# A change to a kernel

A Trainium2 kernel in raw Bass. Each change is traced through the code before it is run; then its result is given, and at the end why.

## The inputs

The reference program's inputs, by name, type and shape:

~~~text
x: float32 [2500, 512]
src: int32 [40000]
dst: int32 [40000]
L0_gnn_W: float32 [512, 512]
L0_gnn_b_w: float32 [512]
L0_gnn_a: float32 [1024]
L0_gnn_b_a: float32 []
L0_ffn_Wg: float32 [512, 8]
L0_ffn_bg: float32 [8]
L0_ffn_W1: float32 [8, 512, 256]
L0_ffn_b1: float32 [8, 256]
L0_ffn_W2: float32 [8, 256, 512]
L0_ffn_b2: float32 [8, 512]
~~~

## The kernel

This version passes the check below. Parts that the changes do not touch are left out, as marked.

~~~python
from contextlib import ExitStack
import concourse.bass as bass
from concourse import mybir
P = 128
F32 = mybir.dt.float32
F32R = mybir.dt.float32r
BF16 = mybir.dt.bfloat16
I32 = mybir.dt.int32
I16 = mybir.dt.int16
ALU = mybir.AluOpType
ACT = mybir.ActivationFunctionType
AX = mybir.AxisListType
# ... lines 13 to 15 left out
def gnn_moe_kernel(nc, E, x, x_cols, src, dst, dst_groups, gnn_W, gnn_b_w, gnn_a, gnn_b_a, Wg, bg, W1, b1, W2, b2, out):
    N, D = x.shape
    KT = D // P
    NT = -(-N // P)
    LAST = N - (NT - 1) * P
    NTN = NT * P
# ... lines 22 to 24 left out
    U = 4
    NG = -(-CH // GC)
    GC_LAST = CH - GC * (NG - 1)
    NGR = -(-NG // RING) * RING
    SR = U
    BACK = 2
    HD = D // 2
    HALF = HD + 1
# ... lines 33 to 38 stand in the diff
    ITEMS = 2 * NT
    TILES = (2 * N + NX * (P - 1)) // P
    ROUNDS = -(-TILES // 4)
    ROUNDS_MIN = -(-(-(-2 * N // P)) // 4)
    YR = 4
# ... lines 44 to 50 stand in the diff
        def sem(name):
            return ctx.enter_context(nc.semaphore(name))
        rden = sb("rden", [P, NT], F32)
        ident = sb("ident", [P, P], F32)
        stats = sb("stats", [P, 2, 2, 6], F32)
        mv = sb("mv", [P, 2, 2, 2], F32)
        std = sb("std", [P, 2, 2], F32)
        rstd = sb("rstd", [P, 2, 2], F32)
        shift = sb("shift", [P, 2, 2], F32)
# ... lines 60 to 65 stand in the diff
            for k in shape[1:]:
                n *= k
            return -(-n * (2 if dt in (BF16, I16) else 4) // 32) * 32
        def sg(name, shape, dt, into=None):
            top[0] += size(shape, dt)
            return (into or ctx).enter_context(nc.sbuf_tensor(name, shape, dt))
        def reach(name, end, into=None):
            if end > top[0]:
                sg(name, [P, (end - top[0]) // 4], F32, into)
            assert top[0] <= end
        first = ctx.enter_context(ExitStack())
        acc = sg("acc", [P, NT + 1, 2, HALF], F32, first)
        x_all = sg("x_all", [P, NT, D], F32, first)
        ring = top[0]
        layer = ctx.enter_context(ExitStack())
        sg("two_slots", [P, 2 * GC, ROW], F32, layer)
# ... lines 82 to 87 stand in the diff
        rows = sg("rows", [P, RING, GC, ROW], F32, first)
        assert layer_end <= top[0]
        before = top[0]
        E1 = sg("E1", [P, 3, GC, P], F32, first)
        E2x = sg("E2x", [P, 3, GC, P], F32, first)
        Wt = sg("Wt", [P, 3, GC, P], F32, first)
        S = sg("S", [P, SR + 1, GC, P], F32, first)
        after = top[0]
# ... lines 96 to 105 left out
        win_n = sg("win_n", [1, 3, NG], F32, first)
        zero_r = sg("zero_r", [1, NG], F32, first)
        win_w = sg("win_w", [1, 2, NGR + BACK], F32, first)
        s_dot = sg("s_dot", [P, 2, 2, 2], F32, first)
        s_dst = sg("s_dst", [P, NT], F32, first)
        cst2 = sg("cst2", [P, 2], F32, first)
        first.close()
# ... lines 113 to 120 stand in the diff
        bw_b = sg("bw_b", [P, D], F32, layer)
        assert top[0] <= after
        layer.close()
        top[0] = 0
        W2_hi = sg("W2_hi", [P, NX, HF, D], F32R)
        xg = sg("xg", [P, YR, D], F32)
        reach("gap1", size(acc.shape, F32))
        layer = ctx.enter_context(ExitStack())
        hot_r = sg("hot_r", [P, ITEMS, P], BF16, layer)
        reach("y_and_y_b", size(acc.shape, F32) + size([P, YR + 2, D], F32), layer)
        hot_v = sg("hot_v", [P, 2, ITEMS, TILES], BF16, layer)
        reach("hidden", size(acc.shape, F32) + size([P, YR + 8, D], F32), layer)
        hot_p = sg("hot_p", [P, 3, ITEMS, TILES], BF16, layer)
        hot_t = sg("hot_t", [P, ITEMS, TILES], BF16, layer)
        layer.close()
        hot_end, top[0] = top[0], size(acc.shape, F32)
        y = sg("y", [P, YR, D], F32)
        y_b = sg("y_b", [P, 2, D], F32)
        xgT = sg("xgT", [P, 2, KT * P], F32)
# ... lines 140 to 143 left out
        assert hot_end <= top[0]
        minus_i = sg("minus_i", [P, P], F32R)
        W1_e = sg("W1_e", [P, NX, KT, F], F32)
        W2_e = sg("W2_e", [P, NX, HF, D], F32)
# ... lines 148 to 156 left out
        layer = ctx.enter_context(ExitStack())
        second = top[0]
        xn2 = sg("xn2", [P, 2, 2, D], F32, layer)
        xnT = sg("xnT", [P, 2, KT, 2, P], F32, layer)
        layer.close()
        top[0] = second
        b2_b = sg("b2_b", [P, NX, D], F32)
        logT = sg("logT", [NX, 2, 2 * P], F32)
        Wg_sb = sg("Wg_sb", [P, KT, NX], F32)
# ... lines 166 to 199 left out
        begun = sg("begun", [1, 4 * ROUNDS, NX], F32)
        first_tile = sg("first_tile", [1, 4 * ROUNDS], F32)
        turn = sg("turn", [1, YR], I32)
        adds_i = sg("adds_i", [1, 4 * ROUNDS, YR], I32)
        adds_f = sg("adds_f", [1, 4 * ROUNDS, YR], F32)
        place_i = sg("place_i", [1, YR], I32)
        pair = [ctx.enter_context(nc.psum_tensor(f"ps{i}", [P, 2, 512], F32)) for i in range(4)]
# ... lines 207 to 213 stand in the diff
        ps_E2, ps_id = ps[6].rearrange("p (c n) -> p c n", c=GC), ps[7][:, 0:3 * HP]
        ps_logT = [ps[6], ps[7]]
        ps_logit, ps_sum, ps_inv, ps_share = ps[4], ps[5], ps[6], ps[7]
        ps_lo = [ps[2], ps[3]]
        ps_x, ps_hT, ps_hid, ps_y = ps[0], ps[1], [ps[2], ps[3]], [ps[4], ps[5]]
        def halves(ap):
            return ap.rearrange("p (a d) -> p a d", a=2)
        def x_of(t):
# ... lines 222 to 236 stand in the diff
        st_row = [[sem(f"st_row{s}{j}") for j in range(2)] for s in range(2)]
        got = [sem(f"got{r}") for r in range(RING)]
        exp_ok, id_ok = sem("exp_ok"), sem("id_ok")
        max_ok = [sem("max_ok0"), sem("max_ok1")]
        S_ok, agg_ok = sem("S_ok"), sem("agg_ok")
        xexp_ok, xmax_ok, xS_ok, xagg_ok = (sem(n) for n in ("xexp_ok", "xmax_ok", "xS_ok", "xagg_ok"))
        acc_ok, added, xadded, odd_ok = sem("acc_ok"), sem("added"), sem("xadded"), sem("odd_ok")
        st_xn = [[sem(f"st_xn_{s}{j}") for j in range(2)] for s in range(2)]
        ld_b = sem("ld_b")
        ld_late, ld_W1 = sem("ld_late"), sem("ld_W1")
        ld_W2 = [sem(f"ld_W2_{e}") for e in range(NX)]
        W2_hi_ok, W2_lo_ps, W2_lo_ok, hidT_lo = sem("W2_hi_ok"), sem("W2_lo_ps"), sem("W2_lo_ok"), sem("hidT_lo")
        minus_ok = sem("minus_ok")
        x1_ok, stats2_ok, aggr2_ok, std2_ok, rstd2_ok, xn2_ok = (sem(n) for n in (
            "x1_ok", "stats2_ok", "aggr2_ok", "std2_ok", "rstd2_ok", "xn2_ok"))
        xnT_ps, xnT_ok, logT_ps, logT_ok, logit_ps = (sem(n) for n in (
            "xnT_ps", "xnT_ok", "logT_ps", "logT_ok", "logit_ps"))
        shift_ok, exp2_ok, cnt_ok, cnt_ps = sem("shift_ok"), sem("exp2_ok"), sem("cnt_ok"), sem("cnt_ps")
        hot_v_ok, hot_ok, hot_p_ok = sem("hot_v_ok"), sem("hot_ok"), sem("hot_p_ok")
        inv_ps, share_ps, src_ok, routed = sem("inv_ps"), sem("share_ps"), sem("src_ok"), sem("routed")
        consts_ok, share_ok = sem("consts_ok"), sem("share_ok")
        st_x1 = sem("st_x1")
        gi_ok, si_ok = sem("gi_ok"), sem("si_ok")
        got_x = [sem(f"got_x{r}") for r in range(YR)]
        put_y = [sem(f"put_y{r}") for r in range(YR)]
# ... lines 262 to 268 stand in the diff
            return nc.s_assert_within(eng.snap(reg), 0, NX - 1,
                                      skip_runtime_bounds_check_because="the table's words are built so")
        def over_steps(eng, step):
            for u in range(4):
                step(u, u % 2)
            with eng.Fori(2, NT // 4 - 1) as i:
                for s in range(2):
                    step(2 * i + s, s)
            for u in range(NT // 2 - 2, NT // 2 + 2):
                step(u, u % 2)
        def over_tiles(eng, regs, step):
            def some(i, n, at):
                if regs:
                    experts(eng, regs[0:n + 1], i)
                for k in range(n):
                    step(at + k, i + k, regs[k + 1] if regs else None, regs[k] if regs else None,
# ... lines 285 to 287 left out
            n_rounds = rounds_in(eng)
            with eng.Fori(2, n_rounds) as b:
                some(4 * b, 4, 4)
            if regs:
                experts(eng, regs[0:3], 4 * n_rounds)
            for k in range(2):
                step(k, 4 * n_rounds + k, regs[k + 1] if regs else None, regs[k] if regs else None,
                     (False, k == 0, True))
            return n_rounds
        def slot_count(m, r):
            return 16 * (m // YR) + 16 if isinstance(m, int) else 4 * (m - r % YR) + 16
# ... lines 299 to 304 left out
        def window_words(eng, regs, i, back=0, each=RING):
            eng.load(regs, window[0:1, bass.ds(each * i + BACK - back, len(regs))])
# ... lines 307 to 310 left out
            return field(word, 0, 63, NW - 1)
        def extra_in(word):
            return field(word, 6, 31, NT - 1)
        def before_in(word):
            return field(word, 11, 4095, NG * NT)
        def window_of(value):
            return nc.s_assert_within(value, 0, NW - 1, skip_runtime_bounds_check_because="a window of the nodes")
# ... lines 318 to 366 stand in the diff
            sp.wait_ge(win_ok, 2)
            sp.wait_ge(row_ok, NT)
            sp.wait_ge(s_ok, NT // 2)
            def store_xn(u, s):
                for j in range(2):
                    sp.wait_ge(xn2_ok, 2 * u + j + 1)
                    sp.dma_start(xn_table[bass.ds((2 * u + j) * P, P), :], xn2[:, s, j, :]).then_inc(st_xn[s][j], 16)
            def load_W1(e):
                sp.dma_start(W1_e[:, bass.ds(e, 1), :, :].rearrange("p e k f -> p (e k) f"),
                             W1.rearrange("e (k p) f -> p e k f", p=P)[:, bass.ds(e, 1)]
# ... lines 377 to 379 left out
            def x_step(u, s):
                sp.wait_ge(x1_ok, 2 * u + 2)
                for j in range(2):
                    sp.dma_start(halves(result[bass.ds((2 * u + j) * P, P), :]), features(2 * u + j)).then_inc(st_x1, 16)
# ... lines 384 to 387 left out
            with sp.Fori(0, NX // 2) as i:
# ... lines 389 to 394 left out
            with sp.Fori(0, NX) as e:
# ... lines 396 to 398 left out
            for s in range(2):
                for j in range(2):
                    sp.wait_ge(st_xn[s][j], 16 * NT // 4)
            sp.wait_ge(logT_ps, NT // 2)
            sp.dma_start(b2_b[:, :, :].rearrange("p e d -> p (e d)"),
                         b2.rearrange("e d -> (e d)").partition_broadcast(P)).then_inc(ld_b, 16)
            sp.wait_ge(routed, 1)
# ... lines 406 to 413 stand in the diff
            nc.gpsimd.memset(rows[:, 0:2, :, ROW - 1:ROW], 0.0).then_inc(pads, 1)
            nc.gpsimd.memset(x_all[:, NT - 1, :], 0.0).then_inc(x_pad, 1)
            nc.gpsimd.memset(ident[:, :], 0.0).then_inc(zeros_ok, 1)
            pool.wait_ge(zeros_ok, 1)
            nc.gpsimd.affine_select(out=ident[:, :], in_=ident[:, :], compare_op=ALU.not_equal, fill=1.0, base=0,
                                    pattern=[[-1, P]], channel_multiplier=1).then_inc(ident_ok, 1)
            nc.gpsimd.iota(ring_id[:, 0:P], pattern=[[1, P]], base=0, channel_multiplier=0)
            nc.gpsimd.iota(ring_id[:, P:3 * HP], pattern=[[1, HP]], base=0, channel_multiplier=0)
            nc.gpsimd.iota(base[:, :], pattern=[[HP, NW]], base=0, channel_multiplier=0)
            nc.gpsimd.memset(sdst_w[:, NW - 1, 0:HP], 0.0)
# ... lines 424 to 430 stand in the diff
            m.then_inc(ids_ok, 1)
            def gather(g):
                if g >= RING - 1:
                    pool.wait_ge(agg_ok, g - RING + 2)
                for c in range(GC if g < NG - 1 else GC_LAST):
                    nc.gpsimd.indirect_dma_start(
                        out=rows[:, g % RING, c, :], out_offset=None, in_=table,
                        in_offset=bass.IndirectOffsetOnAxis(ap=srcT[:, GC * g + c:GC * g + c + 1], axis=0))\
# ... lines 439 to 453 left out
            nc.gpsimd.iota(beyond_i[:, :], pattern=[[0, ROUNDS], [P, YR]], base=NTN, channel_multiplier=1)
# ... lines 455 to 459 left out
            nc.gpsimd.iota(dst_row[:, 0:4 * ROUNDS], pattern=[[0, ROUNDS], [P, YR]], base=NTN, channel_multiplier=1)
            nc.gpsimd.iota(dst_row[:, 4 * ROUNDS:], pattern=[[0, 1]], base=NTN, channel_multiplier=1)
# ... lines 462 to 467 left out
            nc.gpsimd.affine_select(out=valid[:, :, :], in_=valid[:, :, :], compare_op=ALU.is_ge, fill=0.0,
                                    base=N - 1, pattern=[[0, 2], [-P, NT]], channel_multiplier=-1)\
                .then_inc(consts_ok, 1)
            def copy_gi(i, r):
                nc.gpsimd.tensor_copy(gi[:, r, :], src_row[:, bass.ds(i, 1)]).then_inc(gi_ok, 1)
            def copy_si(i, r):
                nc.gpsimd.tensor_copy(si[:, r, :], dst_row[:, bass.ds(i, 1)]).then_inc(si_ok, 1)
            words = [pool.alloc_register(f"pool_need{k}") for k in range(YR)]
            def needs(i):
                pool.load(words, need[0:1, bass.ds(i, YR)])
# ... lines 478 to 480 left out
            def row_step(i, r, has_gather=True):
                peeled = isinstance(i, int)
                has_add = not (peeled and i < LAG)
                def wait_to_add():
                    counts = adds_needed((r - LAG) % YR)
                    pool.wait_ge(y_ok, i - LAG + 1)
                    for k in range(YR):
                        pool.wait_ge(put_y[k], counts[k])
                    pool.sem_inc(add_free, 1)
# ... lines 490 to 499 left out
                if not (peeled and i + 1 < LAG):
                    if not (peeled and i + 1 - LAG < YR):
                        pool.wait_ge(put_y[(r + 1 - LAG) % YR], slot_count(i + 1 - LAG, r + 1 - LAG))
# ... lines 503 to 505 left out
                if has_gather:
                    nc.gpsimd.indirect_dma_start(
                        out=xg[:, r, :], out_offset=None, in_=xn_table,
                        in_offset=bass.IndirectOffsetOnAxis(ap=gi[:, r, :], axis=0)).then_inc(got_x[r], 16)
# ... lines 510 to 514 left out
                if has_add:
                    nc.gpsimd.indirect_dma_start(
                        out=result, out_offset=bass.IndirectOffsetOnAxis(ap=si[:, (r - LAG) % YR, :], axis=0),
                        in_=y[:, (r - LAG) % YR, :], in_offset=None, compute_op=ALU.add)\
                        .then_inc(put_y[(r - LAG) % YR], 16)
            pool.wait_ge(x1_ok, NT)
            for r in range(YR):
                nc.gpsimd.dma_start(halves(result[NTN + r * P:NTN + (r + 1) * P, :]), features(NT - 1))\
                    .then_inc(put_y[r], 16)
# ... lines 524 to 527 left out
            pool.wait_ge(st_x1, 16 * NT)
# ... lines 529 to 534 left out
            n_rounds = rounds_in(pool)
            with pool.Fori(2, n_rounds) as b:
                for r in range(YR):
                    row_step(YR * b + r, r)
            for k in range(LAG):
                row_step(YR * n_rounds + k, k % YR, has_gather=False)
        @block.tensor
        def _(pe):
            regs = [pe.alloc_register(f"pe_window{k}") for k in range(RING)]
            def products(u, s, first):
                pe.wait_ge(xT_lo, u + 1)
                three = [(0, 0), (1, 0), (0, 1)]
                for j in range(2):
# ... lines 548 to 550 left out
                    for k in range(KT):
                        for a, b in three:
                            m = pe.matmul(ps_h[s][j][:, :], xT[:, s, a, k, j * P:(j + 1) * P], Wb[:, b, k, :],
                                          start=(n == 0), stop=(n == 3 * KT - 1))
# ... lines 555 to 558 left out
            for k in range(KT):
                m = pe.matmul(ps_mean[:, :], mean_w[:, :], Wf[:, k, :], start=(k == 0), stop=(k == KT - 1))
            m.then_inc(mean_ps, 1)
            pe.wait_ge(W_ok, 1)
            products(0, 0, True)
            products(1, 1, True)
            with pe.Fori(1, NT // 4 - 1) as i:
                products(2 * i, 0, False)
                products(2 * i + 1, 1, False)
            products(NT // 2 - 2, 0, False)
            pe.wait_ge(ident_ok, 1)
            pe.wait_ge(mm_ok, 1)
            for k in range(2):
                m = pe.transpose(psT[0][k][0:1, 0:NG], group_mm[0:NG, k:k + 1], ident[0:NG, 0:NG])
            m.then_inc(mm_ps, 1)
            products(NT // 2 - 1, 1, False)
            pe.wait_ge(xT_lo, NT // 2)
            pe.wait_ge(row_ok, NT - 2)
            for b in range(len(ps_d)):
                last = b == len(ps_d) - 1
                pe.wait_ge(s_dst_ok, NT // 2 if last else NT // 2 - 1)
                if last:
# ... lines 581 to 591 left out
            def group(g, r, i, chunks=GC):
                pe.wait_ge(S_ok, g + 1)
                if not (isinstance(g, int) and g < 2):
# ... lines 595 to 598 left out
                with pe.If(extra > 0):
                    before = pe.snap(before_in(word))
                    with pe.Fori(0, extra) as n:
# ... lines 602 to 611 left out
            with pe.Fori(1, NG // RING) as i:
# ... lines 613 to 618 left out
            def normal_T(u, s):
                for j in range(2):
                    pe.wait_ge(xn2_ok, 2 * u + j + 1)
                    if j == 0 and not (isinstance(u, int) and u < 2):
                        pe.wait_ge(xnT_ok, u - 1)
                    for k in range(KT):
                        m = pe.transpose(psT[s][j][:, k * P:(k + 1) * P], xn2[:, s, j, k * P:(k + 1) * P], ident[:, :])
                m.then_inc(xnT_ps, 1)
            def logits(u, s):
                pe.wait_ge(xnT_ok, u + 1)
                if not (isinstance(u, int) and u < 2):
                    pe.wait_ge(logT_ok, u - 1)
                for k in range(KT):
                    m = pe.matmul(ps_logT[s][0:NX, 0:2 * P], Wg_sb[:, k, :],
                                  xnT[:, s, k, :, :].rearrange("p j n -> p (j n)"), start=(k == 0), stop=(k == KT - 1))
                m.then_inc(logT_ps, 1)
            def logits_of_nodes(u, s):
                pe.wait_ge(logT_ok, u + 1)
                for j in range(2):
                    m = pe.matmul(ps_logit[:, bass.ds((2 * u + j) * NX, NX)], logT[:, s, j * P:(j + 1) * P],
                                  ident[0:NX, 0:NX], start=True, stop=True)
                m.then_inc(logit_ps, 1)
            def route_step(u, s):
                peeled = isinstance(u, int)
# ... lines 643 to 684 left out
            def tile_step(i, n, e_mid, e_old, parts):
                s, r, peeled = i % 2, i % YR, isinstance(n, int)
# ... lines 687 to 694 left out
                if new:
# ... lines 696 to 698 left out
                    for k in range(KT):
# ... lines 700 to 703 left out
                if mid:
# ... lines 705 to 708 left out
                    for k in range(KT):
                        m = pe.matmul(ps_hid[1 - s][:, 0:F], xgT[:, 1 - s, k * P:(k + 1) * P],
                                      W1_e[:, bass.ds(e, 1), k, :].rearrange("p e f -> p (e f)"),
                                      start=(k == 0), stop=(k == KT - 1))
# ... lines 713 to 715 left out
                if old:
# ... lines 717 to 720 left out
                    terms = [(k, a, W) for W in (W2_hi, W2_e.bitcast(F32R)) for a in range(2) for k in range(HF)
                             if not (a == 1 and W is not W2_hi)]
                    for c, (k, a, W) in enumerate(terms):
                        m = pe.matmul(ps_y[s][:, :], hidT[:, s, a, k * P:(k + 1) * P],
                                      W[:, bass.ds(e, 1), k, :].rearrange("p e d -> p (e d)"),
                                      start=(c == 0), stop=(c == len(terms) - 1))
                    m.then_inc(y_ps, 1)
            def tile_count(n, i):
                return 16 * (n // YR + 1) if isinstance(n, int) else 4 * (n - i % YR) + 16
            shares(0)
            pe.wait_ge(routed, 1)
            pe.wait_ge(ld_W1, 16 * NX)
            pe.wait_ge(W2_lo_ok, HF * NX)
            pe_experts = [pe.alloc_register(f"pe_expert{k}") for k in range(5)]
            over_tiles(pe, pe_experts, tile_step)
        @block.scalar
# ... lines 737 to 750 stand in the diff
                act.wait_ge(Wc_ok, k + 1)
                nc.scalar.activation(Wb[:, 0, k, :], Wf[:, k, :], ACT.Copy).then_inc(W_hi, 1)
            high_xT(1, 1)
            std_of(1, 1)
            def scores(u, s, i):
                if not (isinstance(u, int) and u < 2):
                    for j in range(2):
                        act.wait_ge(st_row[s][j], 16 * i)
                act.wait_ge(dot_ok, 4 * u + 4)
                for k, scale in enumerate((1.0, SLOPE)):
                    m = nc.scalar.activation(rows[:, s, 0:2, S_SRC + k:S_SRC + k + 1], s_dot[:, s, 0, :].unsqueeze(2),
                                             ACT.Identity, bias=cst2[:, k:k + 1], scale=scale)
                m.then_inc(s_ok, 1)
                nc.scalar.activation(s_dst[:, bass.ds(2 * u, 2)], s_dot[:, s, 1, :], ACT.Copy).then_inc(s_dst_ok, 1)
            def step(u, s, i, ahead):
                if ahead > 1:
                    high_xT(u + 2, s)
# ... lines 768 to 783 stand in the diff
                n = min(4, NT - 4 * b) * P
                nc.scalar.activation(sdst_w[:, 8 * b:8 * b + 2 * n // P:2, :],
                                     ps_d[b][:, 0:n].rearrange("p (t n) -> p t n", n=P), ACT.Copy).then_inc(d_ok, 1)
            def weights(q, r, w, n=GC):
                low = E2x[:, 0, :, :] if q == 2 else ps_E2
                for k, (e, scale) in enumerate(((E1[:, q, :, :], 1.0), (low, SLOPE))):
                    for c in range(n):
                        bias = rows[:, r, c, S_SRC + k:S_SRC + k + 1]
                        m = nc.scalar.activation(e[:, c, :], sdst_w[:, bass.ds(w, 1), :].rearrange("p w n -> p (w n)"), ACT.Exp,
                                                 bias=bias, scale=scale)
                return m
            def extras(r, chunks):
                word = act.snap(regs[r])
                extra = act.snap(extra_in(word))
                with act.If(extra > 0):
                    w, before = act.snap(window_in(word)), act.snap(before_in(word))
                    with act.Fori(0, extra) as n:
# ... lines 801 to 810 left out
            act.wait_ge(cst_ok, 1)
            nc.scalar.activation(spare[:, 2:3], cst2[:, 0:1], ACT.Exp)
            with act.Fori(0, NG // RING) as i:
# ... lines 814 to 819 left out
            def std2_of(u, s):
                act.wait_ge(aggr2_ok, u + 1)
                nc.scalar.activation(std[:, s, :], mv[:, s, :, 1], ACT.Sqrt, bias=eps[:, :]).then_inc(std2_ok, 1)
            def xn_of(u, s):
                act.wait_ge(rstd2_ok, 2 * u + 2)
                for j in range(2):
                    if not (isinstance(u, int) and u < 2):
                        if j == 0:
                            act.wait_ge(xnT_ps, u - 1)
                        act.wait_ge(st_xn[s][j], 16 * (u // 2) if isinstance(u, int) else u * 8 - 8 * s)
                    nc.scalar.activation(halves(xn2[:, s, j, :]), features(2 * u + j), ACT.Identity,
                                         bias=shift[:, s, j:j + 1], scale=rstd[:, s, j:j + 1]).then_inc(xn2_ok, 1)
            def xnT_of(u, s):
                act.wait_ge(xnT_ps, u + 1)
                if not (isinstance(u, int) and u < 2):
                    act.wait_ge(logT_ps, u - 1)
                for j in range(2):
                    m = nc.scalar.activation(xnT[:, s, :, j, :], psT[s][j].rearrange("p (k n) -> p k n", k=KT), ACT.Copy)
                m.then_inc(xnT_ok, 1)
            def logT_of(u, s):
                act.wait_ge(logT_ps, u + 1)
                if not (isinstance(u, int) and u < 2):
                    act.wait_ge(logit_ps, u - 1)
                nc.scalar.activation(logT[:, s, :], ps_logT[s][0:NX, 0:2 * P], ACT.Identity, bias=bg_c[:, :])\
                    .then_inc(logT_ok, 1)
            def route_step(u, s):
                peeled = isinstance(u, int)
# ... lines 847 to 860 left out
            def share_of(m, r):
                if not (isinstance(m, int) and m < YR):
                    act.wait_ge(put_y[r], slot_count(m, r))
                act.wait_ge(yb_ok, m + 1)
                nc.scalar.activation(y[:, r, :], y_b[:, r % 2, :], ACT.Copy, scale=share[:, bass.ds(m, 1)])\
                    .then_inc(y_ok, 1)
            def tile_step(i, n, _, __, parts):
                s, peeled = i % 2, isinstance(n, int)
                new, mid, old = parts
                if old:
# ... lines 871 to 873 left out
                    nc.scalar.activation(hidT[:, s, 0, :], ps_hT[:, 0:F], ACT.Copy).then_inc(hidT_ok, 1)
                if new:
# ... lines 876 to 878 left out
                    nc.scalar.activation(xgT[:, s, :], ps_x[:, :], ACT.Copy).then_inc(x_ok, 1)
# ... lines 880 to 888 left out
            act.wait_ge(st_x1, 16 * NT)
            nc.scalar.activation(minus_i[:, :], ident[:, :], ACT.Copy, scale=-1.0).then_inc(minus_ok, 1)
            def W2_low(e):
                for k in range(HF):
                    act.wait_ge(W2_lo_ps, HF * e + k + 1)
                    nc.scalar.activation(W2_e[:, e, k, :].bitcast(F32R), ps_lo[k][:, :], ACT.Copy).then_inc(W2_lo_ok, 1)
            for e in range(NX):
                act.wait_ge(ld_W2[e], 16)
                nc.scalar.activation(W2_hi[:, e, :, :], W2_e[:, e, :, :], ACT.Copy).then_inc(W2_hi_ok, 1)
                if e:
                    W2_low(e - 1)
            W2_low(NX - 1)
            nc.scalar.activation(spare[:, 2:3], eps[:, :], ACT.Gelu_apprx_tanh)
# ... lines 902 to 911 stand in the diff
            n_dv = [0]
            def link(ins):
                n_dv[0] += 1
                ins.then_inc(dv, 1)
                dve.wait_ge(dv, n_dv[0])
            nc.vector.memset(zero_r[:, :], 0.0)
# ... lines 918 to 932 stand in the diff
            def node_rows(u, s, i):
                for j in range(2):
                    dve.wait_ge(h_ps, 2 * u + j + 1)
                    if not (isinstance(u, int) and u < 2):
                        dve.wait_ge(st_row[s][j], 16 * i)
                    if j == 0:
                        dve.wait_ge(rstd_ok, u + 1)
                    nc.vector.scalar_tensor_tensor(out=halves(rows[:, s, j, 0:2 * HALF])[:, :, 0:HD], in0=halves(ps_h[s][j]),
                                                   scalar=rstd[:, s, j:j + 1], in1=halves(bw_b[:, :]),
                                                   op0=ALU.mult, op1=ALU.add).then_inc(row_ok, 1)
                    dve.wait_ge(row_ok, 2 * u + j + 1)
                    if j == 0 and not (isinstance(u, int) and u < 2):
                        dve.wait_ge(s_dst_ok, u - 1)
                    for k in range(2):
                        nc.vector.tensor_tensor_reduce(
                            halves(junk[:, 2 * k + j, :]), halves(rows[:, s, j, 0:2 * HALF])[:, :, 0:HD],
# ... lines 949 to 955 stand in the diff
            for k in range(KT):
# ... lines 957 to 963 stand in the diff
            dve.wait_ge(cst_ok, 1)
            dve.wait_ge(ld_edge, 48)
            for k in range(2):
                m = nc.vector.tensor_reduce(group_mm[0:NG, k:k + 1], dst_g[0:NG, :], AX.X, (ALU.min, ALU.max)[k])
            m.then_inc(mm_ok, 1)
# ... lines 969 to 986 stand in the diff
            link(nc.vector.tensor_single_scalar(win_i[:, :, :], win_i[:, :, :], HP.bit_length() - 1, ALU.arith_shift_right))
            link(nc.vector.tensor_single_scalar(win_i[:, 0, :], win_i[:, 0, :], NW - 2, ALU.min))
            link(nc.vector.tensor_tensor(win_i[:, 1, :], win_i[:, 1, :], win_i[:, 0, :], ALU.subtract))
            link(nc.vector.tensor_single_scalar(win_i[:, 1, :], win_i[:, 1, :], 1, ALU.arith_shift_right))
            link(nc.vector.tensor_copy(win_n[:, 0, :], win_i[:, 1, :]))
            link(nc.vector.tensor_tensor_scan(win_n[:, 1, :], win_n[:, 0, :], zero_r[:, :], 0.0, ALU.add, ALU.add))
            link(nc.vector.memset(win_w[:, :, :], 0.0))
# ... lines 994 to 1001 left out
            def lanes(k, g, w):
                return nc.vector.tensor_tensor(lane[:, k, :], dstT[:, bass.ds(GC * g, GC)],
                                               base[:, bass.ds(w, 1)].to_broadcast([P, GC]), ALU.subtract)
            def masked(q, k, w, n=GC):
                turn_of = dve.snap((w & 1) * HP)
                for c in range(n):
                    m = nc.vector.scalar_tensor_tensor(
                        out=S[:, k, c, :], in0=ps_id[:, bass.ds(turn_of, P)], scalar=lane[:, k, c:c + 1],
                        in1=Wt[:, q, c, :], op0=ALU.is_equal, op1=ALU.mult)
                return m
            def add(q, w, count):
                for part, tile in ((slice(HP, P), w >> 1), (slice(0, HP), (w + 1) >> 1)):
                    a = acc[part, bass.ds(tile, 1), :, :].rearrange("p t a d -> p (t a) d")
                    m = nc.vector.tensor_tensor(a, a, ps_agg[q][part, :, 0:HALF], ALU.add)
                m.then_inc(count, 1)
            def settle(sem_, at):
                dve.wait_ge(sem_, at)
                nc.vector.memset(spare[:, 0:1], 0.0)
# ... lines 1020 to 1026 left out
            def add_extra(n_added, w, at):
                if n_added is not None:
# ... lines 1029 to 1034 left out
            def extras(g, n_added, word, chunks):
                extra = dve.snap(extra_in(word))
                with dve.If(extra > 0):
# ... lines 1038 to 1040 left out
                    with dve.If(extra > 1):
                        with dve.Fori(1, extra) as n:
# ... lines 1043 to 1078 left out
            with dve.Fori(1, NG // U) as i:
# ... lines 1080 to 1095 left out
            nc.vector.memset(spare[:, 0:1], 0.0).then_inc(acc_ok, 1)
            def x1_of(u, s):
                for j in range(2):
                    a = features(2 * u + j)
                    nc.vector.scalar_tensor_tensor(out=a, in0=a, scalar=rden[:, bass.ds(2 * u + j, 1)],
                                                   in1=halves(x_of(2 * u + j)), op0=ALU.mult, op1=ALU.add).then_inc(x1_ok, 1)
                dve.wait_ge(x1_ok, 2 * u + 2)
                nc.vector.memset(spare[:, 0:1], 0.0)
                for j in range(2):
                    a = features(2 * u + j)
                    m = nc.vector.bn_stats(stats[:, s, j, :], a)
                m.then_inc(stats2_ok, 1)
                if not (isinstance(u, int) and u < 2):
                    dve.wait_ge(rstd2_ok, 2 * u - 2)
                dve.wait_ge(stats2_ok, u + 1)
                nc.vector.memset(spare[:, 1:2], 0.0)
                for j in range(2):
                    m = nc.vector.bn_aggr(mv[:, s, j, :], stats[:, s, j, :])
                m.then_inc(aggr2_ok, 1)
            def normal2(u, s):
                dve.wait_ge(std2_ok, u + 1)
                if not (isinstance(u, int) and u < 2):
                    dve.wait_ge(xn2_ok, 2 * u - 2)
                nc.vector.reciprocal(rstd[:, s, :], std[:, s, :]).then_inc(rstd2_ok, 1)
                dve.wait_ge(rstd2_ok, 2 * u + 1)
                nc.vector.scalar_tensor_tensor(out=shift[:, s, :], in0=mv[:, s, :, 0], scalar=-1.0, in1=rstd[:, s, :],
# ... lines 1122 to 1129 left out
            with dve.Fori(1, NT // 4 - 1) as i:
# ... lines 1131 to 1215 left out
            V.memset(spare[:, 0:1], 0.0).then_inc(routed, 1)
# ... lines 1217 to 1246 left out
            def tile_step(i, n, e_mid, e_old, parts):
                s, peeled = i % 2, isinstance(n, int)
# ... lines 1249 to 1255 left out
                if mid:
# ... lines 1257 to 1260 left out
                    nc.vector.tensor_tensor(hid[:, 1 - s, :], ps_hid[1 - s][:, 0:F],
                                            b1_b[:, bass.ds(e, 1), :].rearrange("p e f -> p (e f)"), ALU.add)\
# ... lines 1263 to 1265 left out
                if old:
# ... lines 1267 to 1270 left out
                    nc.vector.tensor_tensor(y_b[:, s, :], ps_y[s][:, :],
                                            b2_b[:, bass.ds(e, 1), :].rearrange("p e d -> p (e d)"), ALU.add)\
# ... lines 1273 to 1275 left out
_INS = ["x", "x_cols", "src", "dst", "dst_groups", "L0_gnn_W", "L0_gnn_b_w", "L0_gnn_a", "L0_gnn_b_a", "L0_ffn_Wg",
        "L0_ffn_bg", "L0_ffn_W1", "L0_ffn_b1", "L0_ffn_W2", "L0_ffn_b2"]
def kernel(**inputs):
    import numpy as _np
    import concourse.bacc as _bacc
    from concourse import mybir as _mybir
    from concourse.bass_utils import run_bass_kernel_spmd as _run
    nc = _bacc.Bacc("TRN2", target_bir_lowering=False, num_devices=1)
    arrays, args = {}, []
    laid = {name: _np.asarray(a) for name, a in inputs.items()}
    n, d = laid["x"].shape
    edges = laid["src"].shape[0]
    x_rows = _np.zeros((-(-n // 256) * 256, d), laid["x"].dtype)
    x_rows[0:n] = laid["x"]
    laid["x_cols"] = x_rows.reshape(-1, 256, d // 128, 128).transpose(0, 3, 2, 1).reshape(-1, 128, 2 * d)
    groups = -(-edges // 512)
    src_p, dst_p = _np.zeros(groups * 512, _np.int32), _np.full(groups * 512, 4095, _np.float32)
    src_p[0:edges], dst_p[0:edges] = laid["src"], laid["dst"]
    laid["src"], laid["dst"], laid["dst_groups"] = (
        src_p.reshape(-1, 128).T, dst_p.reshape(-1, 128).T, dst_p.reshape(-1, 512))
    for name in _INS:
        a = _np.ascontiguousarray(laid[name])
        if a.ndim == 0:
# ... lines 1299 to 1306 stand in the diff
~~~

## The check

Each version is built for the chip and then run in the instruction-level simulator with its race detector on. The run must end, and the outputs must be finite and agree with the reference within bounds. A version can fail by a data race, a semaphore race, a deadlock, NaN or inf, wrong values, a read of memory that it has not written, or a refusal by the build. The simulator fills memory that was never written with NaN and refuses most reads of bytes that still belong to an earlier tile.

## Change 1, to the kernel above

~~~diff
--- before.py
+++ after.py
@@ -33,6 +33,7 @@
     ROW = 2 * HALF + 2
     ONE, S_SRC = HD, 2 * HALF - 1
     HP = P // 2
+    AHEAD = 4
     NW = 2 * NT
     NX, F = W1.shape[0], W1.shape[2]
     HF = F // P
@@ -44,7 +45,8 @@
     LAG = YR + 2
     table = nc.dram_tensor("node_table", [NTN, ROW], F32).ap()
     xn_table = nc.dram_tensor("xn_table", [NTN, D], F32).ap()
-    result = nc.dram_tensor("result", [NTN + YR * P, D], F32).ap()
+    result = out
+    assert result.shape[0] == NTN + YR * P
     with ExitStack() as ctx:
         def sb(name, shape, dt):
             return ctx.enter_context(nc.sbuf_tensor(name, shape, dt))
@@ -60,6 +62,8 @@
         spare = sb("spare", [P, 3], F32)
         start = sb("start", [P, 5], F32)
         eps = sb("eps", [P, 1], F32)
+        moments = sb("moments", [P, 2, 2, 2], F32)
+        minus_mean = sb("minus_mean", [P, 2, 2], F32)
         top = [0]
         def size(shape, dt):
             n = 1
@@ -82,6 +86,7 @@
         xT = sg("xT", [P, 2, 2, KT, 2 * P], F32R, layer)
         Wb = sg("Wb", [P, 2, KT, D], F32R, layer)
         Wf = sg("Wf", [P, KT, D], F32, layer)
+        junk = sg("junk", [P, 4, D], F32, layer)
         layer_end = top[0]
         layer.close()
         top[0] = ring
@@ -113,8 +118,7 @@
         top[0] = 0
         layer = ctx.enter_context(ExitStack())
         sg("edges_and_ring", [P, before // 4], F32, layer)
-        junk = sg("junk", [P, 4, D], F32, layer)
-        xf = sg("xf", [P, 2, KT, 2 * P], F32, layer)
+        xf = sg("xf", [P, AHEAD, KT, 2 * P], F32, layer)
         dst_g = sg("dst_g", [P, GC * P], F32, layer)
         mean_w = sg("mean_w", [P, P], F32, layer)
         a_b = sg("a_b", [P, 2, D], F32, layer)
@@ -207,7 +211,7 @@
         ps = [pair[i // 2][:, i % 2, :] for i in range(8)]
         psT = [[ps[2 * s], ps[2 * s + 1]] for s in range(2)]
         ps_h = [[ps[4], ps[5]], [ps[6], ps[7]]]
-        ps_mean = ps[0]
+        ps_mean, ps_junk = ps[0], ps[1:3]
         ps_d = [ps[3], ps[2], ps[4], ps[5], ps[7]]
         assert 4 * len(ps_d) - 4 <= NT - 2 and NT <= 4 * len(ps_d)
         ps_agg = pair[0:3]
@@ -222,15 +226,15 @@
             return x_all[:, bass.ds(t, 1), :].rearrange("p t d -> p (t d)")
         def features(t):
             return acc[:, bass.ds(t, 1), :, 0:HD].rearrange("p t a d -> p (t a) d")
-        ld_x = [[sem(f"ld_x{s}{j}") for j in range(2)] for s in range(2)]
+        ld_x = [[sem(f"ld_x{s}{j}") for j in range(2)] for s in range(AHEAD)]
         ld_W, ld_edge, ld_par = sem("ld_W"), sem("ld_edge"), sem("ld_par")
         x_pad, pads, ident_ok, ids_ok, zeros_ok = sem("x_pad"), sem("pads"), sem("ident_ok"), sem("ids_ok"), sem("zeros_ok")
         dv = sem("dv_setup")
         W_hi, W_ok, cst_ok, mean_w_ok, mean_ps, Wc_ok = (sem(n) for n in (
             "W_hi", "W_ok", "cst_ok", "mean_w_ok", "mean_ps", "Wc_ok"))
-        ld_xT = [sem("ld_xT0"), sem("ld_xT1")]
+        ld_xT = [sem(f"ld_xT{s}") for s in range(AHEAD)]
         mm_ps, win_ok, mm_ok = sem("mm_ps"), sem("win_ok"), sem("mm_ok")
-        bn_ok, stats_ok, std_ok, rstd_ok = (sem(n) for n in ("bn_ok", "stats_ok", "std_ok", "rstd_ok"))
+        stats_ok, std_ok, rstd_ok = (sem(n) for n in ("stats_ok", "std_ok", "rstd_ok"))
         xT_hi, xT_lo = sem("xT_hi"), sem("xT_lo")
         h_ps, row_ok, d_ps, d_ok = (sem(n) for n in ("h_ps", "row_ok", "d_ps", "d_ok"))
         dot_ok, s_ok, s_dst_ok = sem("dot_ok"), sem("s_ok"), sem("s_dst_ok")
@@ -262,7 +266,7 @@
         need_ok, add_free = sem("need_ok"), sem("add_free")
         x_ps, x_ok, hid_ps, hid_ok, gelu_ok, hidT_ps, hidT_ok, y_ps, yb_ok, y_ok = (sem(n) for n in (
             "x_ps", "x_ok", "hid_ps", "hid_ok", "gelu_ok", "hidT_ps", "hidT_ok", "y_ps", "yb_ok", "y_ok"))
-        st_out = sem("st_out")
+        all_in = sem("all_in")
         def experts(eng, regs, i):
             eng.load(regs, expert_of[0:1, bass.ds(i, len(regs))])
         def expert_in(eng, reg):
@@ -318,49 +322,41 @@
         block = ctx.enter_context(nc.Block())
         @block.sync
         def _(sp):
-            def load_x(u, s, j):
-                if u is not None:
-                    tile = x[0:(NT - 1) * P, :].rearrange("(t p) d -> t p d", p=P)[bass.ds(2 * u + j, 1)]
-                    sp.dma_start(x_all[:, bass.ds(2 * u + j, 1), :].rearrange("p t d -> p (t d)"),
-                                 tile.rearrange("t p d -> (t p) d")).then_inc(ld_x[s][j], 16)
-                else:
-                    sp.wait_ge(x_pad, 1)
-                    sp.dma_start(x_all[0:LAST, NT - 1, :], x[(NT - 1) * P:N, :]).then_inc(ld_x[s][j], 16)
+            def load_x(u):
+                for j in range(2):
+                    t = 2 * u + j
+                    if t < NT - 1:
+                        sp.dma_start(x_all[:, t, :], x[t * P:(t + 1) * P, :]).then_inc(ld_x[u % AHEAD][j], 16)
+                    else:
+                        sp.wait_ge(x_pad, 1)
+                        sp.dma_start(x_all[0:LAST, t, :], x[t * P:N, :]).then_inc(ld_x[u % AHEAD][j], 16)
             def store_rows(u, s, i):
                 sp.wait_ge(s_ok, u + 1)
                 for j in range(2):
                     sp.wait_ge(row_ok, 2 * u + j + 1)
                     sp.dma_start(table[bass.ds((2 * u + j) * P, P), :], rows[:, s, j, :])\
                         .then_inc(st_row[s][j], 16)
-            def load_xT(u, s):
-                sp.dma_start(xf[:, s, :, :].rearrange("p k n -> p (k n)"),
-                             x_cols[bass.ds(u, 1)].rearrange("u p c -> (u p) c")).then_inc(ld_xT[s], 16)
+            def load_xT(u):
+                sp.dma_start(xf[:, u % AHEAD, :, :].rearrange("p k n -> p (k n)"), x_cols[u]).then_inc(ld_xT[u % AHEAD], 16)
             sp.dma_start(Wf[:, :, :], gnn_W.rearrange("(k p) n -> p k n", p=P)).then_inc(ld_W, 16)
-            load_xT(0, 0)
-            load_x(0, 0, 0)
-            load_x(0, 0, 1)
-            load_xT(1, 1)
-            load_x(1, 1, 0)
-            load_x(1, 1, 1)
+            for u in range(2):
+                load_xT(u)
+                load_x(u)
             sp.dma_start(bw_b[:, :], gnn_b_w.partition_broadcast(P)).then_inc(ld_par, 16)
             sp.dma_start(a_b[:, :, :].rearrange("p a d -> p (a d)"), gnn_a.partition_broadcast(P)).then_inc(ld_par, 16)
             sp.dma_start(ba_b[:, :], gnn_b_a.partition_broadcast(P)).then_inc(ld_par, 16)
             sp.dma_start(dst_g[0:NG, :], dst_groups[:, :]).then_inc(ld_edge, 16)
             sp.dma_start(srcT[:, :], src[:, :]).then_inc(ld_edge, 16)
             sp.dma_start(dstT[:, :], dst[:, :]).then_inc(ld_edge, 16)
-            def load_ahead(u, s, last=False):
-                sp.wait_ge(xT_lo, u - 1)
-                load_xT(u, s)
-                sp.wait_ge(stats_ok, u - 1)
-                for j in range(2):
-                    load_x(*((None, s, j) if last and j == 1 else (u, s, j)))
-            load_ahead(2, 0)
-            with sp.Fori(0, 3) as i:
-                for s in range(2):
-                    load_ahead(2 * i + s + 3, 1 - s)
-                    store_rows(2 * i + s, s, i)
-            load_ahead(9, 1, True)
-            for u in range(6, NT // 2):
+            for u in range(2, AHEAD):
+                load_xT(u)
+                load_x(u)
+            for u in range(NT // 2):
+                if u + AHEAD < NT // 2:
+                    sp.wait_ge(xT_lo, u + 1)
+                    load_xT(u + AHEAD)
+                    sp.wait_ge(std_ok, u + 1)
+                    load_x(u + AHEAD)
                 store_rows(u, u % 2, u // 2)
             sp.wait_ge(d_ok, len(ps_d))
             sp.wait_ge(cst_ok, 1)
@@ -406,8 +402,9 @@
             n_rounds = rounds_in(sp)
             for r in range(YR):
                 sp.wait_ge(put_y[r], 16 * n_rounds + 16)
-            sp.dma_start(out[0:N // 2, :], result[0:N // 2, :]).then_inc(st_out, 16)
-            sp.wait_ge(st_out, 32)
+            sp.sem_inc(all_in, 1)
+            sp.wait_ge(st_x1, 16 * NT)
+            sp.wait_ge(all_in, 1)
         @block.gpsimd
         def _(pool):
             nc.gpsimd.memset(rows[:, 0:2, :, ONE:ONE + 1], 1.0)
@@ -424,7 +421,7 @@
             for u in range(NT // 2):
                 pool.wait_ge(xT_hi, u + 1)
                 nc.gpsimd.tensor_tensor(xT[:, u % 2, 1, :, :].rearrange("p k n -> p (k n)"),
-                                        xf[:, u % 2, :, :].rearrange("p k n -> p (k n)"),
+                                        xf[:, u % AHEAD, :, :].rearrange("p k n -> p (k n)"),
                                         xT[:, u % 2, 0, :, :].rearrange("p k n -> p (k n)").bitcast(F32), ALU.subtract)\
                     .then_inc(xT_lo, 1)
                 m = nc.gpsimd.memset(acc[:, 2 * u:(2 * u + 2 if u < NT // 2 - 1 else NT + 1), :, :], 0.0)
@@ -737,14 +734,29 @@
         def _(act):
             regs = [act.alloc_register(f"act_window{k}") for k in range(RING)]
             def std_of(u, s):
-                act.wait_ge(stats_ok, u + 1)
-                nc.scalar.activation(std[:, s, :], mv[:, s, :, 1], ACT.Sqrt, bias=eps[:, :]).then_inc(std_ok, 1)
+                for j in range(2):
+                    act.wait_ge(ld_x[u % AHEAD][j], 16 * (u // AHEAD) + 16)
+                    nc.scalar.activation(ps_junk[j][:, :], x_of(2 * u + j), ACT.Copy, accum_out=moments[:, s, 0, j:j + 1])\
+                        .then_inc(stats_ok, 1)
+                act.wait_ge(stats_ok, 5 * u + 2)
+                nc.scalar.activation(minus_mean[:, s, :], moments[:, s, 0, :], ACT.Copy, scale=-1.0 / D).then_inc(stats_ok, 1)
+                act.wait_ge(stats_ok, 5 * u + 3)
+                for j in range(2):
+                    nc.scalar.activation(ps_junk[j][:, :], x_of(2 * u + j), ACT.Square, bias=minus_mean[:, s, j:j + 1],
+                                         accum_out=moments[:, s, 1, j:j + 1]).then_inc(stats_ok, 1)
+                act.wait_ge(stats_ok, 5 * u + 5)
+                if u >= 2:
+                    act.wait_ge(rstd_ok, u - 1)
+                else:
+                    act.wait_ge(dv, 1)
+                nc.scalar.activation(std[:, s, :], moments[:, s, 1, :], ACT.Sqrt, bias=eps[:, :], scale=1.0 / D)\
+                    .then_inc(std_ok, 1)
             def high_xT(u, s):
-                act.wait_ge(ld_xT[s], 16 * (u // 2) + 16 if isinstance(u, int) else u * 8 + 16 - 8 * s)
-                if not (isinstance(u, int) and u < 2):
+                act.wait_ge(ld_xT[u % AHEAD], 16 * (u // AHEAD) + 16)
+                if u >= 2:
                     act.wait_ge(h_ps, 2 * u - 2)
                 nc.scalar.activation(xT[:, s, 0, :, :].rearrange("p k n -> p (k n)"),
-                                     xf[:, s, :, :].rearrange("p k n -> p (k n)"), ACT.Copy).then_inc(xT_hi, 1)
+                                     xf[:, u % AHEAD, :, :].rearrange("p k n -> p (k n)"), ACT.Copy).then_inc(xT_hi, 1)
             high_xT(0, 0)
             std_of(0, 0)
             for k in range(KT):
@@ -768,16 +780,10 @@
                     std_of(u + 2, s)
                 if not (isinstance(u, int) and u < 1):
                     scores(u - 1, 1 - s, i)
-            step(0, 0, 0, 2)
-            act.wait_ge(cst_ok, 1)
-            step(1, 1, 0, 2)
-            step(2, 0, 0, 2)
-            with act.Fori(1, NT // 4 - 2) as i:
-                step(2 * i + 1, 1, i, 2)
-                step(2 * i + 2, 0, i, 2)
-            step(NT // 2 - 3, 1, NT // 4 - 2, 2)
-            step(NT // 2 - 2, 0, NT // 4 - 2, 1)
-            scores(NT // 2 - 2, 0, NT // 4 - 1)
+            for u in range(NT // 2):
+                if u == 1:
+                    act.wait_ge(cst_ok, 1)
+                step(u, u % 2, (u - 1) // 2, 2 if u + 2 < NT // 2 else 0)
             scores(NT // 2 - 1, 1, NT // 4 - 1)
             for b in range(len(ps_d)):
                 act.wait_ge(d_ps, b + 1)
@@ -902,10 +908,6 @@
             act.wait_ge(routed, 1)
             n_rounds = over_tiles(act, None, tile_step)
             share_of(4 * n_rounds - 1, YR - 1)
-            for r in range(YR):
-                act.wait_ge(put_y[r], 16 * n_rounds + 16)
-            act.dma_start(out[N // 2:N, :], result[N // 2:N, :]).then_inc(st_out, 16)
-            act.wait_ge(st_out, 32)
         @block.vector
         def _(dve):
             regs = [dve.alloc_register(f"dve_window{k}") for k in range(U + BACK)]
@@ -918,15 +920,6 @@
             for k, count_ in enumerate((max_ok[0], max_ok[1], xmax_ok, xS_ok)):
                 nc.vector.memset(start[:, k:k + 1], 0.0).then_inc(count_, 1)
             link(nc.vector.memset(eps[:, :], EPS))
-            def normal(u, s):
-                for j in range(2):
-                    dve.wait_ge(ld_x[s][j], 16 * (u // 2 + 1) if isinstance(u, int) else u * 8 + 16 - 8 * s)
-                    nc.vector.bn_stats(stats[:, s, j, :], x_of(2 * u + j)).then_inc(bn_ok, 1)
-                dve.wait_ge(bn_ok, 2 * u + 2)
-                nc.vector.memset(spare[:, s:s + 1], 0.0)
-                for j in range(2):
-                    m = nc.vector.bn_aggr(mv[:, s, j, :], stats[:, s, j, :])
-                m.then_inc(stats_ok, 1)
             def rstd_of(u, s):
                 dve.wait_ge(std_ok, u + 1)
                 nc.vector.reciprocal(rstd[:, s, :], std[:, s, :]).then_inc(rstd_ok, 1)
@@ -949,7 +942,6 @@
                             halves(a_b[:, 1 - k, :]), 1.0, 0.0, ALU.mult, ALU.add,
                             s_dot[:, s, k, j:j + 1]).then_inc(dot_ok, 1)
             nc.vector.memset(mean_w[:, :], 1.0 / D).then_inc(mean_w_ok, 1)
-            normal(0, 0)
             dve.wait_ge(mean_ps, 1)
             for k in range(KT):
                 nc.vector.tensor_tensor(Wf[:, k, :], Wf[:, k, :], ps_mean[:, :], ALU.subtract).then_inc(Wc_ok, 1)
@@ -957,7 +949,6 @@
                 dve.wait_ge(W_hi, k + 1)
                 m = nc.vector.tensor_tensor(Wb[:, 1, k, :], Wf[:, k, :], Wb[:, 0, k, :].bitcast(F32), ALU.subtract)
             m.then_inc(W_ok, 1)
-            normal(1, 1)
             dve.wait_ge(ld_par, 48)
             nc.vector.tensor_copy(cst2[:, 0:1], ba_b[:, :])
             nc.vector.tensor_scalar(cst2[:, 1:2], ba_b[:, :], SLOPE, None, ALU.mult).then_inc(cst_ok, 1)
@@ -969,18 +960,9 @@
             dve.wait_ge(pads, 1)
             def step(u, s, i, ahead):
                 rstd_of(u, s)
-                if ahead > 1:
-                    normal(u + 2, s)
                 node_rows(u, s, i)
-            step(0, 0, 0, 2)
-            step(1, 1, 0, 2)
-            step(2, 0, 1, 2)
-            with dve.Fori(1, NT // 4 - 2) as i:
-                step(2 * i + 1, 1, i, 2)
-                step(2 * i + 2, 0, i + 1, 2)
-            step(NT // 2 - 3, 1, NT // 4 - 2, 2)
-            step(NT // 2 - 2, 0, NT // 4 - 1, 1)
-            step(NT // 2 - 1, 1, NT // 4 - 1, 0)
+            for u in range(NT // 2):
+                step(u, u % 2, u // 2, 2 if u + 2 < NT // 2 else 0)
             dve.wait_ge(mm_ps, 1)
             for k in range(2):
                 link(nc.vector.tensor_scalar(win_i[:, k, :], psT[0][k][0:1, 0:NG], float(N - 1), None, ALU.min))
@@ -1299,8 +1281,8 @@
             a = a.reshape(1)
         arrays[f"in_{name}_dram"] = a
         args.append(nc.dram_tensor(f"in_{name}_dram", a.shape, _mybir.dt.from_np(a.dtype), kind="ExternalInput").ap())
-    shape = _np.shape(inputs["x"])
-    args.append(nc.dram_tensor("out_0_dram", shape, _mybir.dt.float32, kind="ExternalOutput").ap())
+    rows_out = -(-n // P) * P + 4 * P
+    args.append(nc.dram_tensor("out_0_dram", (rows_out, d), _mybir.dt.float32, kind="ExternalOutput").ap())
     gnn_moe_kernel(nc, edges, *args)
     r = _run(nc, [arrays], core_ids=[0])
-    return r.results[0]["out_0_dram"]
+    return r.results[0]["out_0_dram"][0:n]
~~~

### Trace

1. Hunks in order.
- `AHEAD = 4`; `result = out`, now `NTN + YR * P` rows, host slices `[0:n]`.
- New SBUF `moments` [P,2,2,2], `minus_mean` [P,2,2].
- `junk` moves from the layer at `before` to the layer after `Wf`; `xf` grows from 2 to 4 slots.
- `ps_junk = ps[1:3]`, banks 1 and 2.
- `ld_x`, `ld_xT` get 4 slots; `bn_ok` removed; `st_out` becomes `all_in`.
- SP: unrolled loads four ahead; final output copies on SP and ACT removed.
- Pool reads `xf[:, u % AHEAD]`.
- ACT: `std_of` computes mean and variance itself; loop unrolled.
- DVE: `normal` removed; loop unrolled.

2. Sizes. The old SP loop ends with `load_ahead(9, 1, True)`, so NT // 2 = 10, NT = 20. `psT[s][j][:, k*P:(k+1)*P]` and `ps_h[s][j][:, :]` against `Wb[:, b, k, :]` give D = 512, KT = 4. The host pads edges in groups of 512 and `dst_g` is GC*P wide, so GC = 4. ROW = 2*257+2 = 516.

3. Does `xf` still fit under `after`? The span `after - before`: E1, E2x, Wt are 3*4*128*4 = 6144 B each, S is 5*4*128*4 = 10240 B, total 28672. Old content: junk 8192, xf 2*4096 = 8192, dst_g 2048, mean_w 512, a_b 4096, bw_b 2048, sum 25088, plus a line for `ba_b` if it lies in the unprinted part. New: xf 16384 and no junk, the same 25088. `assert top[0] <= after` sees an unchanged total.

4. Does `junk` fit in the ring? two_slots 2*4*516*4 = 16512, xT 16384, Wb 16384, Wf 8192: 57472; with junk 65664. A ring slot is 8256 B, so `assert layer_end <= top[0]` needs RING >= 8 (66048). The old layout needed RING >= 7. RING is in lines left out. `NG // U` and `NG // RING` loops with U = 4 suit 8, but the printed lines do not fix it. With RING = 8, junk lies at bytes 57472 to 65664 of `rows`, slots 6 and 7. Gathers write there after Pool's `ids_ok` and unprinted waits; the last junk write increments `dot_ok`, ACT waits `dot_ok >= 40` before `s_ok` 10, and the last `store_rows` waits that. The gather's wait on the table stores is not printed; it must exist for `table` itself, and it then carries this chain.

5. `ld_x` counts. Slot u%4 receives u = 0,4,8 / 1,5,9 / 2,6 / 3,7. ACT waits 16*(u//4)+16: u=0 16, u=5 32, u=9 48. Can a second DMA on one semaphore fill the count early? `load_x(u+4)` follows `sp.wait_ge(std_ok, u + 1)`, which comes after ACT's wait for u. `load_xT(u+4)` follows `xT_lo >= u+1`; Pool's subtract follows `xT_hi >= u+1`, so both readers of that `xf` slot are done and ACT has passed its `ld_xT` wait. One DMA per semaphore is in flight.

6. Deadlock between SP and ACT? ACT order: high_xT(0), std_of(0), W copies, high_xT(1), std_of(1), then step u: high_xT(u+2), std_of(u+2), scores(u-1). SP iteration u needs `xT_lo` u+1, `std_ok` u+1, then `s_ok` u+1 from ACT step u+1, which needs tiles u+3, loaded before the loop or in iteration u-1. For u=5: loads tile 9, stores rows 5 after ACT step 6 (tile 8, loaded in iteration 4). `std_of(u+2)` waits `rstd_ok >= u+1`, given at the head of DVE step u. `high_xT(u+2)` waits `h_ps >= 2u+2`. No cycle. `dv >= 1` is met by the first `link`, the `eps` memset.

7. `scores` indices. step(u) passes i = (u-1)//2 to scores(u-1): u=3 gives scores(2,0,1), wait `st_row[0] >= 16`; u=9 gives scores(8,0,4), 64; last scores(9,1,4), 64. Those are the stores of the tile two earlier. The middle lines of ACT's `step` are unprinted context between `high_xT` and `std_of`.

8. `std_of` internals. Five increments per call: u=0 waits 2, 3, 5; u=1 waits 7, 8, 10; u=9 waits 47, 48, 50. Read-after-write of `moments[.,0]`, `minus_mean`, `moments[.,1]` is each guarded. Square of (x - mean) summed, times 1/D plus eps, under Sqrt gives the biased std, as before. PSUM output is fp32 and 512 wide, one bank. Write-after-read on `std[:, s]`: `rstd_ok >= u-1` covers DVE's reciprocal of u-2. `moments[:, s, 1]` is rewritten at u+2 after the Sqrt of u on the same engine; ACT has no wait on `std_ok`, but `rstd_ok` of an earlier call covers it: std_of(u+1) waits `rstd_ok >= u` only, tile u-1. In step u, `high_xT(u+2)` waits `h_ps`, which does not follow from `std_ok` u+1 for u=1; for later u `h_ps(u)` reuses `ps_h` after node rows u-2. So queue order and the intervening `stats_ok` waits separate the Sqrt's read from the write; later instructions on the strict FIFO ScalarE queue have completed in between (the PSUM page of the Trainium skill calls that queue strict FIFO). Same for Copy of u+1 into `ps_junk[j]` after Square of u: `stats_ok >= 5u+5` orders it directly.

9. Banks 1 and 2 against TensorE. Bank 1 is `psT[0][1]`, written by the `group_mm` transpose after products(8), with waits `ident_ok`, `mm_ok`. Bank 2 is `ps_d[1]`. The last ACT junk writes are in std_of(9), in step 7, after high_xT(9). What orders the transpose after them? products(8) waits `xT_lo >= 9`, from high_xT(8) in step 6, before std_of(8) and std_of(9). The reuse wait for `ps_h[0]` is in lines 548 to 550, left out; it guards node_rows(6), at most `row_ok >= 14` or so. node_rows(6) follows `rstd_ok >= 7`, hence `std_ok >= 7`, the end of std_of(6). `mm_ok` is raised before DVE's loop. So TensorE has seen ACT only up to high_xT(8) and nothing of std_of(8) or std_of(9). The transpose `psT[0][1][0:1, 0:NG]` writes partition 0 of bank 1, and `ps_junk[0][:, :]` writes all partitions of bank 1. Nothing printed orders these writes; the skill's PSUM page says two engines on one bank and quadrant collide. ACT can also overwrite the group maxima after the transpose, before DVE reads them at `mm_ps >= 1`, and DVE's read itself follows `std_ok >= 10`, so it always sees whichever landed last. high_xT(9) needs `h_ps >= 16`, the end of products(7); std_of(9) follows it, while the transposes follow products(8) by little, so the two overlap in time.

10. Bank 2: `ps_d` writes wait `s_dst_ok >= 9`, from scores(8) in step 9, after all of std_of. Closed. Bank 0 (`ps_mean`) is untouched.

11. Tail. SP waits `put_y[r]`, `st_x1 >= 320` and its own `all_in`; all writes to `result` have landed at exit. Later `stats` and `mv` users write before reading.

12. Weighing. Bank 1 holds an unordered pair of ACT and TensorE writes on every schedule, met near the end of the first phase, before any wrong window value could matter. A build refusal in step 4 depends on RING and is less likely. The forecast is a data race on PSUM bank 1.

Verdict before the run: it fails with a data race (chance of passing: 7 in 100).

### Result

The version failed with a data race.

~~~text
PsumBankConflict: PSUM bank conflict (core 0): PE WRITE(ps0) and the earlier Activation WRITE(ps0) both use PSUM bank 1, partitions 0-31, and nothing orders them: the earlier instruction is Activation instruction #87 and engine PE is only synchronized with Activation instructions through #76.
Prior Instruction I-4907 : ACT Activation wait:S[ld_x10]>=48 out=[dt.float32@ps0_set+512:[[1024, 128], [1, 512]], dt.float32@moments_set+4:[[8, 128], [1, 1]]] in=[dt.float32@x_all_set+9216:[[10240, 128], [1, 512]], 0, 1, 0] func=ActivationFunctionType.Copy  update:S[stats_ok]++1
Current Instruction I-2215 :  PE Matmult out=[dt.float32@ps0_set+512:[[1024, 1], [1, 79]]] in=[dt.float32@ident_set:[[128, 79], [1, 79]], dt.float32@group_mm_set+1:[[2, 79], [1, 1]]] start_tensor_calc=True stop_tensor_calc=True is_transpose=True tile_size=(128, 32) tile_position=(0, 0)  update:S[mm_ps]++1
~~~

## Trying a fix

Step 9 found this: Activation #87, waiting `ld_x10 >= 48`, is tile 18's Copy in `std_of(9)`, while PE, synchronized only through #76, writes its `mm_ps` transpose into bank 1. The transposes need `std_ok` to reach 10; step 10 already closes bank 2.

~~~diff
--- before.py
+++ after.py
@@ -566,4 +566,5 @@
             pe.wait_ge(ident_ok, 1)
             pe.wait_ge(mm_ok, 1)
+            pe.wait_ge(std_ok, NT // 2)
             for k in range(2):
                 m = pe.transpose(psT[0][k][0:1, 0:NG], group_mm[0:NG, k:k + 1], ident[0:NG, 0:NG])
~~~

The tenth `std_ok` comes from a Sqrt that waited `stats_ok >= 50`, after every write into `ps_junk`. The new risk is a cycle: `std_of(9)` needs `h_ps >= 16`, `rstd_ok >= 8` and tile 19, all reached with products up to 7, so PE already has issued what it needs. `std_ok` ends at 10. Still open is a later fault in the moved `junk`, whose guard against the gathers is not printed, or in the new tail. Chance of passing: 88 in 100.

The patched version passed the check.

The pass confirms the forecast: the added wait closes the bank 1 conflict, and no second fault appeared in the simulator; the patched version was not run on a chip. It cures the fault and keeps the whole change. It gives up overlap: the transposes and `products(9)` now wait for `std_of(9)`. Another place, untested, is `ps_junk = ps[2:4]`, whose later `ps_d` writes wait for `s_dst_ok >= 9`.

## Why change 1 failed

The rule comes from the message and from the Trainium skill, PSUM — Partial Sum Buffer: two engines on one bank and quadrant need a semaphore between them. Before the change the statistics ran on VectorE into SBUF, so ScalarE did not write that bank in this phase.

A chip can be harmed, depending on timing (not run): an overlap raises `PSUM_COLLISION`, and a late junk write overwrites the group maxima.

The trace in hindsight. The forecast of the trace was right, and step 9 decided it.

Step 7 is false in "unprinted context between `high_xT` and `std_of`": `high_xT(u + 2, s)` is the last line printed before line 768, and the diff prints `std_of(u + 2, s)` as line 768. Step 8 is false in "`rstd_ok` of an earlier call covers it": `rstd_ok >= u` covers tile u-1, not u, as the step itself then noted. The patched version keeps those lines and the checker accepts them.

Step 4 guessed RING and the gather waits; the successful build gives RING >= 8. Step 3's `ba_b` doubt falls, since that layer is fully printed. Step 9's `row_ok >= 14` was a guess at left-out lines. Its "so the two overlap in time" goes further than the message, which shows only that nothing orders the two writes.

To carry over. When a change gives an engine a scratch output in a PSUM bank, list every other name mapped to that bank and check that semaphores order each access by another engine to the same quadrants: after the scratch writes that should come before it, and before those that should come after it.
